# A change to a kernel

A Trainium2 kernel in Tile for eight cores. Each change is traced through the code before it is run; then its result is given, and at the end why.

## The inputs

From the reference program:

~~~python
kernel_name = 'mk_adaln_d1_jaxref_r8_2b9be3'
~~~

The reference program's inputs, by name, type and shape, before any split over the cores:

~~~text
L0_attn_x: bfloat16 [8, 512, 128]
L0_attn_Wq: bfloat16 [128, 128]
L0_attn_bq: bfloat16 [128]
L0_attn_Wk: bfloat16 [128, 128]
L0_attn_bk: bfloat16 [128]
L0_attn_Wv: bfloat16 [128, 128]
L0_attn_bv: bfloat16 [128]
L0_attn_Wp: bfloat16 [128, 128]
L0_attn_bp: bfloat16 [128]
L0_ffn_shared_gate: bfloat16 [256, 128]
L0_ffn_shared_up: bfloat16 [256, 128]
L0_ffn_shared_down: bfloat16 [128, 256]
L0_ffn_gate_w: bfloat16 [8, 128, 256]
L0_ffn_up_w: bfloat16 [8, 128, 256]
L0_ffn_down_w: bfloat16 [8, 256, 128]
L0_ffn_router_w: bfloat16 [8, 128]
L0_ffn_routing_bias: bfloat16 [8]
L0_c: bfloat16 [8, 128]
L0_wmod: bfloat16 [128, 768]
~~~

## The kernel

This version passes the check below.

~~~python
import numpy as np
import ml_dtypes
import concourse.bass as bass
import concourse.tile as tile
from concourse import mybir
from concourse.kernels.custom_comms.mesh import tile_mesh_allgather_device
BF = mybir.dt.bfloat16
FH = mybir.dt.float16
F32 = mybir.dt.float32
ALU = mybir.AluOpType
ACTF = mybir.ActivationFunctionType
ET = mybir.EngineType
AX = mybir.AxisListType
NH = 16
DH = 8
NE = 8
EPS = 1e-5
CHUNKS = ((0, 1), (2, 3))
def input_shard_spec():
    b = ("core_a", "core_b", "hbm")
    return {"L0_attn_x": (b, None, None), "L0_c": (b, None)}
def _consts():
    ident = np.eye(128, dtype=np.float32)
    hm = (np.arange(128)[:, None] // DH == np.arange(NH)[None, :]).astype(np.float32)
    iota = np.broadcast_to(np.arange(NE, dtype=np.float32)[None, :], (128, NE))
    b = np.concatenate([ident, hm, iota], axis=1).astype(ml_dtypes.bfloat16)
    return np.concatenate([ident.astype(np.float16).view(np.uint16), b.view(np.uint16)], axis=1).view(ml_dtypes.bfloat16)
def kernel(tc, ins, outs):
    nc = tc.nc
    out = outs[0]
    V, A, T, G = nc.vector, nc.scalar, nc.tensor, nc.gpsimd
    cst = nc.inline_tensor(_consts(), name="cst")
    with (
        tc.sbuf_pool(name="w", bufs=1) as wp,
        tc.sbuf_pool(name="s", bufs=2) as sp,
        tc.sbuf_pool(name="pt", bufs=3) as pp,
        tc.psum_pool(name="ps", bufs=3) as ps,
        tc.psum_pool(name="ps1", bufs=1) as ps1,
    ):
        x = wp.tile([128, 4, 128], BF, name="x")
        w4 = wp.tile([128, 4, 128], BF, name="w4")
        ct = wp.tile([128, 1], BF, name="ct")
        cs = wp.tile([128, 280], BF, name="cs")
        wmod = wp.tile([128, 768], BF, name="wmod")
        b4 = wp.tile([128, 4], BF, name="b4")
        rw = wp.tile([8, 128], BF, name="rw")
        rbb = wp.tile([128, 8], BF, name="rbb")
        gw = wp.tile([128, 9, 256], BF, name="gw")
        uw = wp.tile([128, 9, 256], BF, name="uw")
        dw = wp.tile([128, 9, 2, 128], BF, name="dw")
        sg = wp.tile([128, 2, 128], BF, name="sg")
        su = wp.tile([128, 2, 128], BF, name="su")
        sd = wp.tile([128, 256], BF, name="sd")
        S = nc.sync
        S.dma_start(out=x[:], in_=ins["L0_attn_x"][0].rearrange("(p j) c -> p j c", j=4))
        A.dma_start(out=ct[:], in_=ins["L0_c"].rearrange("a k -> k a"))
        G.dma_start(out=cs[:], in_=cst[:, :])
        A.dma_start(out=wmod[:], in_=ins["L0_wmod"][:, :])
        S.dma_start(out=w4[:, 0], in_=ins["L0_attn_Wq"][:, :])
        G.dma_start(out=w4[:, 1], in_=ins["L0_attn_Wk"][:, :])
        S.dma_start(out=w4[:, 2], in_=ins["L0_attn_Wv"][:, :])
        G.dma_start(out=w4[:, 3], in_=ins["L0_attn_Wp"][:, :])
        for i, n in enumerate(("bq", "bk", "bv", "bp")):
            S.dma_start(out=b4[:, i : i + 1], in_=ins["L0_attn_" + n][:].unsqueeze(1))
        identh = cs[:, 0:128].bitcast(FH)
        ident = cs[:, 128:256]
        hm = cs[:, 256:272]
        iota = cs[:, 272:280]
        mhalf = wp.tile([128, 4], F32, name="mhalf")
        G.memset(mhalf[:], -0.5)
        eb = wp.tile([128, 4], F32, name="eb")
        G.memset(eb[:], float(np.e))
        onesh = wp.tile([128, 128], FH, name="onesh")
        vaug = wp.tile([128, 4, NH, 9], FH, name="vaug")
        def ln_stats(src, nj, nm):
            st = wp.tile([128, nj, 6], F32, name="st" + nm)
            mv = wp.tile([128, nj, 2], F32, name="mv" + nm)
            for j in range(nj):
                V.bn_stats(st[:, j], src[:, j])
                V.bn_aggr(mv[:, j], st[:, j])
            rs = wp.tile([128, nj], F32, name="rs" + nm)
            V.tensor_scalar(rs[:], mv[:, :, 1], EPS, None, ALU.add)
            G.tensor_tensor(rs[:], rs[:], mhalf[:, 0:nj], ALU.pow)
            return mv, rs
        def ln_T(src, nj, mvrs, sc1, sh, nm, tp):
            mv, rs = mvrs
            xn = wp.tile([128, nj, 128], FH, name="xn" + nm)
            for j in range(nj):
                V.tensor_scalar(xn[:, j], src[:, j], mv[:, j, 0:1], rs[:, j : j + 1], ALU.subtract, ALU.mult)
            for j in range(nj):
                T.transpose(tp[:, j * 128 : (j + 1) * 128], xn[:, j], identh)
            hT = wp.tile([128, nj * 128], FH, name="hT" + nm)
            V.tensor_scalar(hT[:], tp[:, 0 : nj * 128], sc1, sh, ALU.mult, ALU.add)
            return hT
        e1 = wp.tile([128, 1], F32, name="e1")
        A.activation(e1[:], ct[:], ACTF.Exp, scale=-1.0)
        ln1 = ln_stats(x, 4, "1")
        V.tensor_scalar(e1[:], e1[:], 1.0, None, ALU.add)
        V.reciprocal(e1[:], e1[:])
        V.tensor_tensor(e1[:], ct[:], e1[:], ALU.mult)
        cT = wp.tile([128, 2], BF, name="cT")
        V.tensor_copy(cT[:, 0:1], e1[:])
        V.tensor_tensor(cT[:, 1:2], e1[:], cT[:, 0:1], ALU.subtract)
        mps = ps.tile([128, 2, 512], F32, name="mps", tag="S")
        for i in range(6):
            T.matmul(mps[:, 0, 2 * i : 2 * i + 2], wmod[:, i * 128 : (i + 1) * 128], cT[:], start=True, stop=True)
        mod = wp.tile([128, 6], F32, name="mod")
        V.tensor_reduce(mod[:], mps[:, 0, 0:12].rearrange("p (i z) -> p i z", z=2), AX.X, ALU.add)
        V.tensor_scalar(mod[:, 1::3], mod[:, 1::3], 1.0, None, ALU.add)
        sw = wp.tile([128, 4, 128], FH, name="sw")
        A.activation(sw[:, 0:2], w4[:, 0:2], ACTF.Sign)
        A.activation(sw[:, 2:4], w4[:, 2:4], ACTF.Sign)
        al = wp.tile([128, 4], F32, name="al")
        V.tensor_reduce(al[:, 0:2], w4[:, 0:2], AX.X, ALU.add, apply_absolute_value=True)
        V.tensor_scalar(al[:, 0:2], al[:, 0:2], 1.0 / 128, None, ALU.mult)
        bb = wp.tile([128, 4], F32, name="bb")
        V.tensor_copy(bb[:], b4[:])
        wT = wp.tile([128, 4, 128], FH, name="wT")
        wtp = ps.tile([128, 4, 512], FH, name="wtp", tag="S")
        for i in range(3):
            T.transpose(wtp[:, 0, i * 128 : (i + 1) * 128], sw[:, i], identh)
        A.copy(wT[:, 0:3].rearrange("p a b -> p (a b)"), wtp[:, 0, 0:384])
        tp1 = ps.tile([128, 2, 1024], FH, name="tp1", tag="S")
        hT = ln_T(x, 4, ln1, mod[:, 1:2], mod[:, 0:1], "1", tp1[:, 0])
        qk = ps.tile([128, 2, 512], F32, name="qk", tag="S")
        T.matmul(qk[:, 0], wT[:, 0], hT[:], start=True, stop=True)
        T.matmul(qk[:, 1], wT[:, 1], hT[:], start=True, stop=True)
        q = wp.tile([128, 512], FH, name="q")
        k = wp.tile([128, 512], FH, name="k")
        V.tensor_scalar(q[:], qk[:, 0], al[:, 0:1], bb[:, 0:1], ALU.mult, ALU.add)
        A.activation(k[:], qk[:, 1], ACTF.Identity, scale=al[:, 1:2], bias=bb[:, 1:2])
        vps = ps.tile([128, 2, 512], F32, name="vps", tag="S")
        for s in range(4):
            T.matmul(vps[:, 0, s * 128 : (s + 1) * 128], hT[:, s * 128 : (s + 1) * 128], wT[:, 2], start=True, stop=True)
        G.memset(vaug[:], 1.0)
        V.tensor_copy(vaug[:, :, :, 0:8], vps[:, 0].rearrange("p (s h d) -> p s h d", s=4, h=NH))
        qm = [wp.tile([128, NH, len(ch) * 128], FH, name="qm%d" % c) for c, ch in enumerate(CHUNKS)]
        scale = DH ** -0.5
        def mask_head(c, h):
            ch = CHUNKS[c]
            eng = V if (c == 0 and h < 2) or h % 2 == 0 else G
            eng.tensor_scalar(
                qm[c][:, h], q[:, ch[0] * 128 : (ch[-1] + 1) * 128], hm[:, h : h + 1], None, ALU.mult
            )
        def late_loads():
            S.dma_start(out=sg[:], in_=ins["L0_ffn_shared_gate"].rearrange("(p i) h -> p i h", i=2))
            S.dma_start(out=su[:], in_=ins["L0_ffn_shared_up"].rearrange("(p i) h -> p i h", i=2))
            S.dma_start(out=sd[:], in_=ins["L0_ffn_shared_down"][:, :])
            S.dma_start(out=rw[:], in_=ins["L0_ffn_router_w"][:, :])
            S.dma_start(out=rbb[:], in_=ins["L0_ffn_routing_bias"][:].partition_broadcast(128))
            S.dma_start(out=gw[:, 0:8], in_=ins["L0_ffn_gate_w"].rearrange("e h i -> h e i"))
            S.dma_start(out=uw[:, 0:8], in_=ins["L0_ffn_up_w"].rearrange("e h i -> h e i"))
            S.dma_start(out=dw[:, 0:8], in_=ins["L0_ffn_down_w"].rearrange("e (p i) h -> p e i h", i=2))
        late_loads()
        G.memset(onesh[:], 1.0)
        rwT = wp.tile([128, 8], BF, name="rwT")
        gbB = wp.tile([128, 128], F32, name="gbB")
        gabp = wp.tile([128, 2], F32, name="gabp")
        dga = wp.tile([128, 128], FH, name="dga")
        dgb = wp.tile([128, 128], FH, name="dgb")
        def late_prep():
            gg = mod[:, 2::3]
            s2 = wp.tile([128, 2], F32, name="s2")
            V.tensor_scalar(s2[:], gg, 0.0, 2.0, ALU.is_ge, ALU.mult)
            V.scalar_tensor_tensor(gg, gg, -1.0, gg, ALU.mult, ALU.max)
            V.tensor_scalar(gg, gg, 0.25, None, ALU.max)
            V.scalar_tensor_tensor(gg, s2[:], -1.0, gg, ALU.add, ALU.mult)
            V.tensor_reduce(al[:, 2:4], w4[:, 2:4], AX.X, ALU.add, apply_absolute_value=True)
            V.tensor_scalar(al[:, 2:4], al[:, 2:4], 1.0 / 128, None, ALU.mult)
            apg = wp.tile([128, 1], F32, name="apg")
            V.tensor_tensor(apg[:], al[:, 3:4], mod[:, 2:3], ALU.mult)
            V.tensor_scalar(sw[:, 3], sw[:, 3], apg[:], None, ALU.mult)
            V.tensor_tensor(gabp[:, 0:1], mod[:, 2:3], bb[:, 3:4], ALU.mult)
            V.tensor_scalar(gabp[:, 1:2], mod[:, 5:6], 0.5, None, ALU.mult)
            V.tensor_scalar(dga[:], identh, gabp[:, 0:1], None, ALU.mult)
            V.tensor_scalar(dgb[:], identh, gabp[:, 1:2], None, ALU.mult)
            t1 = ps1.tile([128, 1024], FH, name="t1", tag="m")
            T.transpose(t1[:, 0:128], sw[:, 3], identh)
            V.tensor_copy(wT[:, 3], t1[:, 0:128])
            t2 = ps1.tile([128, 512], F32, name="t2", tag="m")
            T.matmul(t2[:, 0:128], onesh[:], dgb[:], start=True, stop=True)
            V.tensor_copy(gbB[:], t2[:, 0:128])
            t3 = ps1.tile([128, 1024], BF, name="t3", tag="m")
            for i in range(2):
                T.transpose(t3[:, i * 128 : (i + 1) * 128], sg[:, i], ident)
                T.transpose(t3[:, 256 + i * 128 : 256 + (i + 1) * 128], su[:, i], ident)
                T.transpose(t3[:, 512 + i * 128 : 512 + (i + 1) * 128], sd[:, i::2], ident)
            T.transpose(t3[:, 768:776], rw[:], ident[0:8, 0:8])
            V.tensor_copy(gw[:, 8], t3[:, 0:256])
            V.tensor_copy(uw[:, 8], t3[:, 256:512])
            V.tensor_copy(dw[:, 8].rearrange("p i h -> p (i h)"), t3[:, 512:768])
            V.tensor_copy(rwT[:], t3[:, 768:776])
        def scale_down():
            for e in (8, 0, 1, 2, 3, 4, 5, 6, 7):
                G.tensor_tensor(dw[:, e], dw[:, e], gbB[:].unsqueeze(1).to_broadcast([128, 2, 128]), ALU.mult)
        def attention(c):
            nj = len(CHUNKS[c])
            hp = 4 // nj
            yps = ps1.tile([128, 512], F32, name="yps%d" % c, tag="y")
            y4 = yps[:, 0 : nj * 144].rearrange("p (j h e) -> p j h e", j=nj, h=NH)
            first = True
            for hg in range(NH // hp):
                for i in range(hp):
                    mask_head(c, hg * hp + i)
                for s2 in range(2):
                    Sp = ps.tile([128, 2, 512], F32, name="S", tag="S")
                    for b in range(2):
                        s = s2 * 2 + b
                        T.matmul(
                            Sp[:, b],
                            k[:, s * 128 : (s + 1) * 128],
                            qm[c][:, hp * hg : hp * hg + hp].rearrange("p h t -> p (h t)"),
                            start=True,
                            stop=True,
                        )
                    P = pp.tile([128, 2, hp, nj, 128], BF, name="P")
                    A.activation(P[:].rearrange("p a b c d -> p (a b c d)"), Sp[:].rearrange("p a b -> p (a b)"), ACTF.Exp, scale=scale)
                    for b in range(2):
                        s = s2 * 2 + b
                        for i in range(hp):
                            h = hp * hg + i
                            for j in range(nj):
                                last = hg == NH // hp - 1 and s == 3 and i == hp - 1 and j == nj - 1
                                T.matmul(y4[:, j, h], P[:, b, i, j], vaug[:, s, h], start=first, stop=last, skip_group_check=True)
                                first = False
            return y4
        def post(c, y4):
            nj = len(CHUNKS[c])
            j0 = CHUNKS[c][0]
            n = nj * 128
            rs = wp.tile([128, nj, NH], F32, name="ysum%d" % c)
            V.reciprocal(rs[:], y4[:, :, :, 8])
            yn = wp.tile([128, nj, 128], FH, name="yn%d" % c)
            V.tensor_tensor(
                yn[:].rearrange("p j (h d) -> p j h d", h=NH),
                y4[:, :, :, 0:8],
                rs[:].unsqueeze(3).to_broadcast([128, nj, NH, 8]),
                ALU.mult,
            )
            ytp = ps1.tile([128, 1024], FH, name="ytp%d" % c, tag="m")
            for j in range(nj):
                T.transpose(ytp[:, j * 128 : (j + 1) * 128], yn[:, j], identh)
            yT = wp.tile([128, n], FH, name="yT%d" % c)
            V.tensor_scalar(yT[:], ytp[:, 0:n], al[:, 2:3], bb[:, 2:3], ALU.mult, ALU.add)
            pps = ps1.tile([128, 4, 128], F32, name="pps%d" % c, tag="m")
            for j in range(nj):
                T.matmul(pps[:, j], ident, x[:, j0 + j], start=True, stop=False)
                T.matmul(pps[:, j], onesh[:], dga[:], start=False, stop=False)
                T.matmul(pps[:, j], yT[:, j * 128 : (j + 1) * 128], wT[:, 3], start=False, stop=True)
            x1 = wp.tile([128, nj, 128], F32, name="x1_%d" % c)
            mvrs = ln_stats(pps, nj, "2%d" % c)
            V.tensor_copy(x1[:], pps[:, 0:nj])
            tp = ps1.tile([128, 1024], FH, name="tp2_%d" % c, tag="m")
            h2T = ln_T(x1, nj, mvrs, mod[:, 4:5], mod[:, 3:4], "2%d" % c, tp)
            lps = ps1.tile([128, 512], F32, name="lps%d" % c, tag="m")
            for j in range(nj):
                T.matmul(lps[:, j * 8 : j * 8 + 8], h2T[:, j * 128 : (j + 1) * 128], rwT[:], start=True, stop=True)
            lg = wp.tile([128, nj, 8], F32, name="lg%d" % c)
            V.tensor_tensor(lg[:], lps[:, 0 : nj * 8].rearrange("p (j e) -> p j e", j=nj), rbb[:].unsqueeze(1).to_broadcast([128, nj, 8]), ALU.add)
            m8 = wp.tile([128, nj, 8], F32, name="m8_%d" % c)
            i8 = wp.tile([128, nj, 8], mybir.dt.uint32, name="i8_%d" % c)
            for j in range(nj):
                V.max(m8[:, j], lg[:, j])
            ng = wp.tile([128, nj, 2], F32, name="ng%d" % c)
            V.tensor_scalar(ng[:], m8[:, :, 0:2], -1.0, None, ALU.mult)
            ex = wp.tile([128, nj, 2], F32, name="ex%d" % c)
            G.tensor_tensor(
                ex[:].rearrange("p j z -> p (j z)"), eb[:, 0 : 2 * nj], ng[:].rearrange("p j z -> p (j z)"), ALU.pow
            )
            for j in range(nj):
                V.max_index(i8[:, j], m8[:, j], lg[:, j])
            i2 = wp.tile([128, nj, 2], F32, name="i2_%d" % c)
            V.tensor_copy(i2[:], i8[:, :, 0:2])
            V.tensor_scalar(ex[:], ex[:], 1.0, None, ALU.add)
            V.reciprocal(ex[:], ex[:])
            sm = wp.tile([128, nj], F32, name="sm%d" % c)
            V.tensor_tensor(sm[:], ex[:, :, 0], ex[:, :, 1], ALU.add)
            V.reciprocal(sm[:], sm[:])
            mn = wp.tile([128, nj, 2], F32, name="mn%d" % c)
            V.tensor_tensor(mn[:], ex[:], sm[:].unsqueeze(2).to_broadcast([128, nj, 2]), ALU.mult)
            w0 = wp.tile([128, nj, 8], FH, name="w0_%d" % c)
            w1 = wp.tile([128, nj, 8], FH, name="w1_%d" % c)
            for j in range(nj):
                V.tensor_scalar(w0[:, j], iota, i2[:, j, 0:1], mn[:, j, 0:1], ALU.is_equal, ALU.mult)
                V.tensor_scalar(w1[:, j], iota, i2[:, j, 1:2], mn[:, j, 1:2], ALU.is_equal, ALU.mult)
            V.tensor_tensor(w0[:], w0[:], w1[:], ALU.add)
            xs = wp.tile([128, 8, n], BF, name="xs%d" % c)
            ne = 4 // nj
            for g in range(8 // ne):
                bps = ps1.tile([128, ne, nj, 128], F32, name="bps", tag="m")
                for i in range(ne):
                    for j in range(nj):
                        e = g * ne + i
                        T.matmul(bps[:, i, j], w0[:, j, e : e + 1].to_broadcast([128, 128]), identh, start=True, stop=True)
                V.tensor_tensor(
                    xs[:, ne * g : ne * g + ne],
                    bps[:].rearrange("p e j t -> p e (j t)"),
                    h2T[:].unsqueeze(1).to_broadcast([128, ne, n]),
                    ALU.mult,
                )
            return x1, h2T, xs
        def ffn(c, x1, h2T, xs):
            nj = len(CHUNKS[c])
            n = nj * 128
            ne = 2 // nj
            order = [8] + list(range(8))
            units = [order[i : i + ne] for i in range(0, 9, ne)]
            hd = wp.tile([128, 9, 2, n], BF, name="hd%d" % c)
            for u, es in enumerate(units):
                m = len(es)
                gu = ps.tile([128, 2, ne, 2, n], F32, name="gu", tag="S")
                for a, e in enumerate(es):
                    for i in range(2):
                        if e == 8:
                            lg, lu = gw[:, 8, i * 128 : (i + 1) * 128], uw[:, 8, i * 128 : (i + 1) * 128]
                            ru = h2T[:]
                        else:
                            lg, lu = gw[:, e, i::2], uw[:, e, i::2]
                            ru = xs[:, e]
                        T.matmul(gu[:, 0, a, i], lg, h2T[:], start=True, stop=True)
                        T.matmul(gu[:, 1, a, i], lu, ru, start=True, stop=True)
                g_ap = gu[:, 0, 0:m].rearrange("p a i t -> p (a i t)")
                u_ap = gu[:, 1, 0:m].rearrange("p a i t -> p (a i t)")
                w = m * 2 * n
                h_ap = hd[:, u * ne : u * ne + m].rearrange("p a i t -> p (a i t)")
                th = sp.tile([128, 512], F32, name="th")
                A.activation(th[:, 0:w], g_ap, ACTF.Tanh, scale=0.5)
                sl = sp.tile([128, 512], BF, name="sl")
                V.scalar_tensor_tensor(sl[:, 0:w], th[:, 0:w], 1.0, g_ap, ALU.add, ALU.mult)
                V.tensor_tensor(h_ap, u_ap, sl[:, 0:w], ALU.mult)
            last = c == len(CHUNKS) - 1
            acc = ps1.tile([128, 4, 128], F32, name="acc%d" % c, tag="y" if last else "m")
            for u, e in enumerate(order):
                for i in range(2):
                    for j in range(nj):
                        T.matmul(
                            acc[:, j],
                            hd[:, u, i, j * 128 : (j + 1) * 128],
                            dw[:, e, i],
                            start=(u == 0 and i == 0 and j == 0),
                            stop=(u == 8 and i == 1 and j == nj - 1),
                            skip_group_check=True,
                        )
            ob = wp.tile([128, n], BF, name="ob%d" % c)
            V.tensor_tensor(ob[:], acc[:, 0:nj].rearrange("p j c -> p (j c)"), x1[:].rearrange("p j c -> p (j c)"), ALU.add)
            every = wp.tile([128, 8, n], BF, name="every%d" % c)
            tile_mesh_allgather_device(tc, every[:], ob[:], "R p f -> S p R f", replica_groups=[list(range(8))])
            j0 = CHUNKS[c][0]
            nc.sync.dma_start(
                out=out.rearrange("b (p j) c -> p b (j c)", j=4)[:, :, j0 * 128 : j0 * 128 + n],
                in_=every[:],
            )
        for c in range(len(CHUNKS)):
            y4 = attention(c)
            if c == 0:
                late_prep()
                scale_down()
            f = post(c, y4)
            ffn(c, *f)
~~~

## The check

Each version is built for the chip and then run in the instruction-level simulator with its race detector on. The run must end, and the outputs must be finite and agree with the reference within bounds. A version can fail by a data race, a semaphore race, a deadlock, NaN or inf, wrong values, a read of memory that it has not written, or a refusal by the build. The simulator fills memory that was never written with NaN and refuses most reads of bytes that still belong to an earlier tile. Tile gives a tile its slot at its first write; tiles of one tag take their slots in the order in which the code first writes them, while other ready work may be reordered; a deadlock over slots is found when the kernel is built.

## Change 1, to the kernel above

~~~diff
--- before.py
+++ after.py
@@ -15,7 +15,7 @@
 DH = 8
 NE = 8
 EPS = 1e-5
-CHUNKS = ((0, 1), (2, 3))
+CHUNKS = ((0, 1), (2,), (3,))
 def input_shard_spec():
     b = ("core_a", "core_b", "hbm")
     return {"L0_attn_x": (b, None, None), "L0_c": (b, None)}
@@ -51,32 +51,23 @@
         sg = wp.tile([128, 2, 128], BF, name="sg")
         su = wp.tile([128, 2, 128], BF, name="su")
         sd = wp.tile([128, 256], BF, name="sd")
+        mhalf = wp.tile([128, 4], F32, name="mhalf")
+        eb = wp.tile([128, 4], F32, name="eb")
+        onesh = wp.tile([128, 128], FH, name="onesh")
+        vaug = wp.tile([128, 4, NH, 9], FH, name="vaug")
+        e1 = wp.tile([128, 1], F32, name="e1")
+        dum = wp.tile([128, 1], F32, name="dum")
         S = nc.sync
-        S.dma_start(out=x[:], in_=ins["L0_attn_x"][0].rearrange("(p j) c -> p j c", j=4))
-        A.dma_start(out=ct[:], in_=ins["L0_c"].rearrange("a k -> k a"))
-        G.dma_start(out=cs[:], in_=cst[:, :])
-        A.dma_start(out=wmod[:], in_=ins["L0_wmod"][:, :])
-        S.dma_start(out=w4[:, 0], in_=ins["L0_attn_Wq"][:, :])
-        G.dma_start(out=w4[:, 1], in_=ins["L0_attn_Wk"][:, :])
-        S.dma_start(out=w4[:, 2], in_=ins["L0_attn_Wv"][:, :])
-        G.dma_start(out=w4[:, 3], in_=ins["L0_attn_Wp"][:, :])
-        for i, n in enumerate(("bq", "bk", "bv", "bp")):
-            S.dma_start(out=b4[:, i : i + 1], in_=ins["L0_attn_" + n][:].unsqueeze(1))
         identh = cs[:, 0:128].bitcast(FH)
         ident = cs[:, 128:256]
         hm = cs[:, 256:272]
         iota = cs[:, 272:280]
-        mhalf = wp.tile([128, 4], F32, name="mhalf")
-        G.memset(mhalf[:], -0.5)
-        eb = wp.tile([128, 4], F32, name="eb")
-        G.memset(eb[:], float(np.e))
-        onesh = wp.tile([128, 128], FH, name="onesh")
-        vaug = wp.tile([128, 4, NH, 9], FH, name="vaug")
         def ln_stats(src, nj, nm):
             st = wp.tile([128, nj, 6], F32, name="st" + nm)
             mv = wp.tile([128, nj, 2], F32, name="mv" + nm)
             for j in range(nj):
                 V.bn_stats(st[:, j], src[:, j])
+            for j in range(nj):
                 V.bn_aggr(mv[:, j], st[:, j])
             rs = wp.tile([128, nj], F32, name="rs" + nm)
             V.tensor_scalar(rs[:], mv[:, :, 1], EPS, None, ALU.add)
@@ -92,56 +83,97 @@
             hT = wp.tile([128, nj * 128], FH, name="hT" + nm)
             V.tensor_scalar(hT[:], tp[:, 0 : nj * 128], sc1, sh, ALU.mult, ALU.add)
             return hT
-        e1 = wp.tile([128, 1], F32, name="e1")
-        A.activation(e1[:], ct[:], ACTF.Exp, scale=-1.0)
-        ln1 = ln_stats(x, 4, "1")
-        V.tensor_scalar(e1[:], e1[:], 1.0, None, ALU.add)
-        V.reciprocal(e1[:], e1[:])
-        V.tensor_tensor(e1[:], ct[:], e1[:], ALU.mult)
-        cT = wp.tile([128, 2], BF, name="cT")
-        V.tensor_copy(cT[:, 0:1], e1[:])
-        V.tensor_tensor(cT[:, 1:2], e1[:], cT[:, 0:1], ALU.subtract)
-        mps = ps.tile([128, 2, 512], F32, name="mps", tag="S")
-        for i in range(6):
-            T.matmul(mps[:, 0, 2 * i : 2 * i + 2], wmod[:, i * 128 : (i + 1) * 128], cT[:], start=True, stop=True)
-        mod = wp.tile([128, 6], F32, name="mod")
-        V.tensor_reduce(mod[:], mps[:, 0, 0:12].rearrange("p (i z) -> p i z", z=2), AX.X, ALU.add)
-        V.tensor_scalar(mod[:, 1::3], mod[:, 1::3], 1.0, None, ALU.add)
-        sw = wp.tile([128, 4, 128], FH, name="sw")
-        A.activation(sw[:, 0:2], w4[:, 0:2], ACTF.Sign)
-        A.activation(sw[:, 2:4], w4[:, 2:4], ACTF.Sign)
-        al = wp.tile([128, 4], F32, name="al")
-        V.tensor_reduce(al[:, 0:2], w4[:, 0:2], AX.X, ALU.add, apply_absolute_value=True)
-        V.tensor_scalar(al[:, 0:2], al[:, 0:2], 1.0 / 128, None, ALU.mult)
-        bb = wp.tile([128, 4], F32, name="bb")
-        V.tensor_copy(bb[:], b4[:])
-        wT = wp.tile([128, 4, 128], FH, name="wT")
-        wtp = ps.tile([128, 4, 512], FH, name="wtp", tag="S")
-        for i in range(3):
-            T.transpose(wtp[:, 0, i * 128 : (i + 1) * 128], sw[:, i], identh)
-        A.copy(wT[:, 0:3].rearrange("p a b -> p (a b)"), wtp[:, 0, 0:384])
-        tp1 = ps.tile([128, 2, 1024], FH, name="tp1", tag="S")
-        hT = ln_T(x, 4, ln1, mod[:, 1:2], mod[:, 0:1], "1", tp1[:, 0])
-        qk = ps.tile([128, 2, 512], F32, name="qk", tag="S")
-        T.matmul(qk[:, 0], wT[:, 0], hT[:], start=True, stop=True)
-        T.matmul(qk[:, 1], wT[:, 1], hT[:], start=True, stop=True)
-        q = wp.tile([128, 512], FH, name="q")
-        k = wp.tile([128, 512], FH, name="k")
-        V.tensor_scalar(q[:], qk[:, 0], al[:, 0:1], bb[:, 0:1], ALU.mult, ALU.add)
-        A.activation(k[:], qk[:, 1], ACTF.Identity, scale=al[:, 1:2], bias=bb[:, 1:2])
-        vps = ps.tile([128, 2, 512], F32, name="vps", tag="S")
-        for s in range(4):
-            T.matmul(vps[:, 0, s * 128 : (s + 1) * 128], hT[:, s * 128 : (s + 1) * 128], wT[:, 2], start=True, stop=True)
-        G.memset(vaug[:], 1.0)
-        V.tensor_copy(vaug[:, :, :, 0:8], vps[:, 0].rearrange("p (s h d) -> p s h d", s=4, h=NH))
+        scale = DH ** -0.5
         qm = [wp.tile([128, NH, len(ch) * 128], FH, name="qm%d" % c) for c, ch in enumerate(CHUNKS)]
-        scale = DH ** -0.5
+        masked = set()
         def mask_head(c, h):
+            if (c, h) in masked:
+                return
+            masked.add((c, h))
             ch = CHUNKS[c]
-            eng = V if (c == 0 and h < 2) or h % 2 == 0 else G
+            eng = G if h % 4 == 3 and (c > 0 or h > 4) else V
             eng.tensor_scalar(
                 qm[c][:, h], q[:, ch[0] * 128 : (ch[-1] + 1) * 128], hm[:, h : h + 1], None, ALU.mult
             )
+        with tc.manual_schedule(engines={ET.Activation, ET.DVE, ET.Pool, ET.PE}):
+            S.dma_start(out=x[:], in_=ins["L0_attn_x"][0].rearrange("(p j) c -> p j c", j=4))
+            A.dma_start(out=ct[:], in_=ins["L0_c"].rearrange("a k -> k a"))
+            G.dma_start(out=cs[:], in_=cst[:, :])
+            S.dma_start(out=w4[:, 0], in_=ins["L0_attn_Wq"][:, :])
+            S.dma_start(out=w4[:, 1], in_=ins["L0_attn_Wk"][:, :])
+            S.dma_start(out=wmod[:], in_=ins["L0_wmod"][:, :])
+            G.dma_start(out=w4[:, 2], in_=ins["L0_attn_Wv"][:, :])
+            G.memset(mhalf[:], -0.5)
+            G.memset(eb[:], float(np.e))
+            G.memset(vaug[:, :, :, 8:9], 1.0)
+            G.memset(onesh[:], 1.0)
+            for i, n in enumerate(("bq", "bk", "bv", "bp")):
+                S.dma_start(out=b4[:, i : i + 1], in_=ins["L0_attn_" + n][:].unsqueeze(1))
+            S.dma_start(out=w4[:, 3], in_=ins["L0_attn_Wp"][:, :])
+            A.activation(e1[:], ct[:], ACTF.Exp, scale=-1.0)
+            mv1, rs1 = ln_stats(x, 4, "1")
+            V.tensor_scalar(e1[:], e1[:], 1.0, None, ALU.add)
+            V.reciprocal(e1[:], e1[:])
+            V.tensor_tensor(e1[:], ct[:], e1[:], ALU.mult)
+            cT = wp.tile([128, 2], BF, name="cT")
+            V.tensor_copy(cT[:, 0:1], e1[:])
+            V.tensor_tensor(cT[:, 1:2], e1[:], cT[:, 0:1], ALU.subtract)
+            sw = wp.tile([128, 4, 128], FH, name="sw")
+            A.activation(sw[:, 0:2], w4[:, 0:2], ACTF.Sign)
+            al = wp.tile([128, 4], F32, name="al")
+            V.tensor_reduce(al[:, 0:2], w4[:, 0:2], AX.X, ALU.add, apply_absolute_value=True)
+            V.tensor_scalar(al[:, 0:2], al[:, 0:2], 1.0 / 128, None, ALU.mult)
+            wT = wp.tile([128, 4, 128], FH, name="wT")
+            wtp = ps.tile([128, 4, 512], FH, name="wtp", tag="S")
+            for i in range(2):
+                T.transpose(wtp[:, 0, i * 128 : (i + 1) * 128], sw[:, i], identh)
+            A.copy(wT[:, 0:2].rearrange("p a b -> p (a b)"), wtp[:, 0, 0:256])
+            mps = ps.tile([128, 2, 512], F32, name="mps", tag="S")
+            for i in range(6):
+                T.matmul(mps[:, 0, 2 * i : 2 * i + 2], wmod[:, i * 128 : (i + 1) * 128], cT[:], start=True, stop=True)
+            mod = wp.tile([128, 6], F32, name="mod")
+            V.tensor_reduce(mod[:], mps[:, 0, 0:12].rearrange("p (i z) -> p i z", z=2), AX.X, ALU.add)
+            V.tensor_scalar(mod[:, 1::3], mod[:, 1::3], 1.0, None, ALU.add)
+            nm1 = wp.tile([128, 4], F32, name="nm1")
+            V.scalar_tensor_tensor(nm1[:], mv1[:, :, 0], -1.0, rs1[:], ALU.mult, ALU.mult)
+            xn = wp.tile([128, 4, 128], FH, name="xn")
+            for j in range(4):
+                if j % 2:
+                    A.activation(xn[:, j], x[:, j], ACTF.Identity, scale=rs1[:, j : j + 1], bias=nm1[:, j : j + 1])
+                else:
+                    V.tensor_scalar(xn[:, j], x[:, j], mv1[:, j, 0:1], rs1[:, j : j + 1], ALU.subtract, ALU.mult)
+            tp1 = ps.tile([128, 2, 1024], FH, name="tp1", tag="S")
+            for j in range(4):
+                T.transpose(tp1[:, j // 2, (j % 2) * 128 : (j % 2) * 128 + 128], xn[:, j], identh)
+            hT = wp.tile([128, 512], FH, name="hT")
+            V.tensor_scalar(hT[:, 0:256], tp1[:, 0, 0:256], mod[:, 1:2], mod[:, 0:1], ALU.mult, ALU.add)
+            A.activation(hT[:, 256:512], tp1[:, 1, 0:256], ACTF.Identity, scale=mod[:, 1:2], bias=mod[:, 0:1])
+            bb = wp.tile([128, 4], F32, name="bb")
+            G.tensor_copy(bb[:], b4[:])
+            q = wp.tile([128, 512], FH, name="q")
+            k = wp.tile([128, 512], FH, name="k")
+            kp = ps.tile([128, 2, 512], F32, name="kp", tag="S")
+            qp = ps.tile([128, 2, 512], F32, name="qp", tag="S")
+            T.matmul(kp[:, 0, 0:256], wT[:, 1], hT[:, 0:256], start=True, stop=True)
+            T.matmul(qp[:, 0, 0:256], wT[:, 0], hT[:, 0:256], start=True, stop=True)
+            T.matmul(kp[:, 1, 0:256], wT[:, 1], hT[:, 256:512], start=True, stop=True)
+            T.matmul(qp[:, 1, 0:256], wT[:, 0], hT[:, 256:512], start=True, stop=True)
+            A.activation(k[:, 0:256], kp[:, 0, 0:256], ACTF.Identity, scale=al[:, 1:2], bias=bb[:, 1:2])
+            V.tensor_scalar(q[:, 0:256], qp[:, 0, 0:256], al[:, 0:1], bb[:, 0:1], ALU.mult, ALU.add)
+            A.activation(k[:, 256:512], kp[:, 1, 0:256], ACTF.Identity, scale=al[:, 1:2], bias=bb[:, 1:2])
+            A.activation(sw[:, 2:4], w4[:, 2:4], ACTF.Sign)
+            for h in range(4):
+                mask_head(0, h)
+            V.tensor_scalar(q[:, 256:512], qp[:, 1, 0:256], al[:, 0:1], bb[:, 0:1], ALU.mult, ALU.add)
+        def make_v():
+            t0 = ps1.tile([128, 1024], FH, name="t0", tag="m")
+            for i in range(2):
+                T.transpose(t0[:, i * 128 : (i + 1) * 128], sw[:, 2 + i], identh)
+            V.tensor_copy(wT[:, 2:4].rearrange("p a b -> p (a b)"), t0[:, 0:256])
+            vps = ps1.tile([128, 512], F32, name="vps", tag="m")
+            for s in range(4):
+                T.matmul(vps[:, s * 128 : (s + 1) * 128], hT[:, s * 128 : (s + 1) * 128], wT[:, 2], start=True, stop=True)
+            V.tensor_copy(vaug[:, :, :, 0:8], vps[:].rearrange("p (s h d) -> p s h d", s=4, h=NH))
         def late_loads():
             S.dma_start(out=sg[:], in_=ins["L0_ffn_shared_gate"].rearrange("(p i) h -> p i h", i=2))
             S.dma_start(out=su[:], in_=ins["L0_ffn_shared_up"].rearrange("(p i) h -> p i h", i=2))
@@ -151,8 +183,6 @@
             S.dma_start(out=gw[:, 0:8], in_=ins["L0_ffn_gate_w"].rearrange("e h i -> h e i"))
             S.dma_start(out=uw[:, 0:8], in_=ins["L0_ffn_up_w"].rearrange("e h i -> h e i"))
             S.dma_start(out=dw[:, 0:8], in_=ins["L0_ffn_down_w"].rearrange("e (p i) h -> p e i h", i=2))
-        late_loads()
-        G.memset(onesh[:], 1.0)
         rwT = wp.tile([128, 8], BF, name="rwT")
         gbB = wp.tile([128, 128], F32, name="gbB")
         gabp = wp.tile([128, 2], F32, name="gabp")
@@ -169,31 +199,37 @@
             V.tensor_scalar(al[:, 2:4], al[:, 2:4], 1.0 / 128, None, ALU.mult)
             apg = wp.tile([128, 1], F32, name="apg")
             V.tensor_tensor(apg[:], al[:, 3:4], mod[:, 2:3], ALU.mult)
-            V.tensor_scalar(sw[:, 3], sw[:, 3], apg[:], None, ALU.mult)
+            wpg = wp.tile([128, 128], FH, name="wpg")
+            V.tensor_scalar(wpg[:], sw[:, 3], apg[:], None, ALU.mult)
             V.tensor_tensor(gabp[:, 0:1], mod[:, 2:3], bb[:, 3:4], ALU.mult)
             V.tensor_scalar(gabp[:, 1:2], mod[:, 5:6], 0.5, None, ALU.mult)
             V.tensor_scalar(dga[:], identh, gabp[:, 0:1], None, ALU.mult)
             V.tensor_scalar(dgb[:], identh, gabp[:, 1:2], None, ALU.mult)
             t1 = ps1.tile([128, 1024], FH, name="t1", tag="m")
-            T.transpose(t1[:, 0:128], sw[:, 3], identh)
+            T.transpose(t1[:, 0:128], wpg[:], identh)
             V.tensor_copy(wT[:, 3], t1[:, 0:128])
+            yield
             t2 = ps1.tile([128, 512], F32, name="t2", tag="m")
             T.matmul(t2[:, 0:128], onesh[:], dgb[:], start=True, stop=True)
             V.tensor_copy(gbB[:], t2[:, 0:128])
+            yield
             t3 = ps1.tile([128, 1024], BF, name="t3", tag="m")
             for i in range(2):
                 T.transpose(t3[:, i * 128 : (i + 1) * 128], sg[:, i], ident)
                 T.transpose(t3[:, 256 + i * 128 : 256 + (i + 1) * 128], su[:, i], ident)
                 T.transpose(t3[:, 512 + i * 128 : 512 + (i + 1) * 128], sd[:, i::2], ident)
             T.transpose(t3[:, 768:776], rw[:], ident[0:8, 0:8])
+            yield
             V.tensor_copy(gw[:, 8], t3[:, 0:256])
             V.tensor_copy(uw[:, 8], t3[:, 256:512])
             V.tensor_copy(dw[:, 8].rearrange("p i h -> p (i h)"), t3[:, 512:768])
             V.tensor_copy(rwT[:], t3[:, 768:776])
+            yield
+            scale_down()
         def scale_down():
             for e in (8, 0, 1, 2, 3, 4, 5, 6, 7):
                 G.tensor_tensor(dw[:, e], dw[:, e], gbB[:].unsqueeze(1).to_broadcast([128, 2, 128]), ALU.mult)
-        def attention(c):
+        def attention(c, res):
             nj = len(CHUNKS[c])
             hp = 4 // nj
             yps = ps1.tile([128, 512], F32, name="yps%d" % c, tag="y")
@@ -223,8 +259,9 @@
                                 last = hg == NH // hp - 1 and s == 3 and i == hp - 1 and j == nj - 1
                                 T.matmul(y4[:, j, h], P[:, b, i, j], vaug[:, s, h], start=first, stop=last, skip_group_check=True)
                                 first = False
-            return y4
-        def post(c, y4):
+                    yield
+            res.append(y4)
+        def post(c, y4, res):
             nj = len(CHUNKS[c])
             j0 = CHUNKS[c][0]
             n = nj * 128
@@ -240,6 +277,7 @@
             ytp = ps1.tile([128, 1024], FH, name="ytp%d" % c, tag="m")
             for j in range(nj):
                 T.transpose(ytp[:, j * 128 : (j + 1) * 128], yn[:, j], identh)
+            yield
             yT = wp.tile([128, n], FH, name="yT%d" % c)
             V.tensor_scalar(yT[:], ytp[:, 0:n], al[:, 2:3], bb[:, 2:3], ALU.mult, ALU.add)
             pps = ps1.tile([128, 4, 128], F32, name="pps%d" % c, tag="m")
@@ -247,16 +285,21 @@
                 T.matmul(pps[:, j], ident, x[:, j0 + j], start=True, stop=False)
                 T.matmul(pps[:, j], onesh[:], dga[:], start=False, stop=False)
                 T.matmul(pps[:, j], yT[:, j * 128 : (j + 1) * 128], wT[:, 3], start=False, stop=True)
+            yield
             x1 = wp.tile([128, nj, 128], F32, name="x1_%d" % c)
             mvrs = ln_stats(pps, nj, "2%d" % c)
             V.tensor_copy(x1[:], pps[:, 0:nj])
+            yield
             tp = ps1.tile([128, 1024], FH, name="tp2_%d" % c, tag="m")
             h2T = ln_T(x1, nj, mvrs, mod[:, 4:5], mod[:, 3:4], "2%d" % c, tp)
+            res.append((x1, h2T))
+            yield
             lps = ps1.tile([128, 512], F32, name="lps%d" % c, tag="m")
             for j in range(nj):
                 T.matmul(lps[:, j * 8 : j * 8 + 8], h2T[:, j * 128 : (j + 1) * 128], rwT[:], start=True, stop=True)
             lg = wp.tile([128, nj, 8], F32, name="lg%d" % c)
             V.tensor_tensor(lg[:], lps[:, 0 : nj * 8].rearrange("p (j e) -> p j e", j=nj), rbb[:].unsqueeze(1).to_broadcast([128, nj, 8]), ALU.add)
+            yield
             m8 = wp.tile([128, nj, 8], F32, name="m8_%d" % c)
             i8 = wp.tile([128, nj, 8], mybir.dt.uint32, name="i8_%d" % c)
             for j in range(nj):
@@ -271,6 +314,7 @@
                 V.max_index(i8[:, j], m8[:, j], lg[:, j])
             i2 = wp.tile([128, nj, 2], F32, name="i2_%d" % c)
             V.tensor_copy(i2[:], i8[:, :, 0:2])
+            yield
             V.tensor_scalar(ex[:], ex[:], 1.0, None, ALU.add)
             V.reciprocal(ex[:], ex[:])
             sm = wp.tile([128, nj], F32, name="sm%d" % c)
@@ -284,7 +328,9 @@
                 V.tensor_scalar(w0[:, j], iota, i2[:, j, 0:1], mn[:, j, 0:1], ALU.is_equal, ALU.mult)
                 V.tensor_scalar(w1[:, j], iota, i2[:, j, 1:2], mn[:, j, 1:2], ALU.is_equal, ALU.mult)
             V.tensor_tensor(w0[:], w0[:], w1[:], ALU.add)
+            yield
             xs = wp.tile([128, 8, n], BF, name="xs%d" % c)
+            res.append(xs)
             ne = 4 // nj
             for g in range(8 // ne):
                 bps = ps1.tile([128, ne, nj, 128], F32, name="bps", tag="m")
@@ -298,8 +344,11 @@
                     h2T[:].unsqueeze(1).to_broadcast([128, ne, n]),
                     ALU.mult,
                 )
-            return x1, h2T, xs
-        def ffn(c, x1, h2T, xs):
+                if g % 2:
+                    yield
+        def ffn(c, res):
+            x1, h2T = res[0]
+            xs = res[1]
             nj = len(CHUNKS[c])
             n = nj * 128
             ne = 2 // nj
@@ -328,6 +377,7 @@
                 sl = sp.tile([128, 512], BF, name="sl")
                 V.scalar_tensor_tensor(sl[:, 0:w], th[:, 0:w], 1.0, g_ap, ALU.add, ALU.mult)
                 V.tensor_tensor(h_ap, u_ap, sl[:, 0:w], ALU.mult)
+                yield
             last = c == len(CHUNKS) - 1
             acc = ps1.tile([128, 4, 128], F32, name="acc%d" % c, tag="y" if last else "m")
             for u, e in enumerate(order):
@@ -350,10 +400,25 @@
                 out=out.rearrange("b (p j) c -> p b (j c)", j=4)[:, :, j0 * 128 : j0 * 128 + n],
                 in_=every[:],
             )
-        for c in range(len(CHUNKS)):
-            y4 = attention(c)
-            if c == 0:
-                late_prep()
-                scale_down()
-            f = post(c, y4)
-            ffn(c, *f)
+        def late():
+            late_loads()
+            make_v()
+            yield
+            yield from late_prep()
+        def back(c, y4):
+            res = []
+            yield from post(c, y4, res)
+            yield from ffn(c, res)
+        bg = [late()]
+        def step():
+            for g in list(bg):
+                if next(g, 0) == 0:
+                    bg.remove(g)
+        with tc.manual_schedule(engines={ET.Activation}):
+            for c in range(len(CHUNKS)):
+                res = []
+                for _ in attention(c, res):
+                    step()
+                bg.insert(0, back(c, res[0]))
+            while bg:
+                step()
~~~

### Trace

1. The diff, hunk by hunk.
 - `CHUNKS` becomes `((0, 1), (2,), (3,))`, so nj is 2, 1, 1. This changes `qm`, `yps`, `every` and the `ne`/`hp` counts.
 - `mhalf`, `eb`, `onesh`, `vaug`, `e1` move up and `dum` is new. The loads move into a manual schedule block.
 - `ln_stats` splits its loop.
 - The prologue is rewritten: `wtp`, `mps`, `tp1`, `kp`, `qp` on tag "S"; `hT`, `q`, `k` in halves; `masked` guards `mask_head`.
 - `G.memset(vaug[:], 1.0)` becomes `G.memset(vaug[:, :, :, 8:9], 1.0)`. The V projection and the copy into `vaug[:, :, :, 0:8]` move into `make_v`, on tag "m".
 - `late_prep`, `attention`, `post`, `ffn` become generators with yields; `wpg` replaces the in-place scaling of `sw[:, 3]`.
 - The driver advances `bg` by `step()` between attention yields.

2. PSUM space. "S" has 3 buffers of two 2 KiB banks, so 6 banks. "m" and "y" on `ps1` with bufs=1 take one bank each, total 8. For nj = 1, `gu` is 2*2*2*128 = 1024 fp32, two banks; `bps` is 4*1*128 = 512 fp32, one bank. The sum fits exactly.

3. Can the prologue deadlock, with PE, Act, DVE and Pool all in written order? The "S" order is wtp, mps, tp1, kp, qp. kp needs wtp's slot, released by `A.copy(wT[:, 0:2]...)`, which stands before kp's matmuls and waits only on the two transposes. qp needs mps's slot, released by `V.tensor_reduce(mod[:], ...)`. The Act order Exp, Sign, copy, xn(1, 3), hT half, k halves needs `rs1` (Pool pow), `nm1` (DVE) and `bb` (Pool copy after the `b4` loads), all produced by earlier lines. No cycle.

4. Do two engines meet in one bank there? `tp1[:, 0]` is read by DVE and `tp1[:, 1]` by Act; each row is 1024 fp16 = 2 KiB, its own bank. `kp[:, 0]` and `kp[:, 1]` are also separate banks, so Act reading the first while PE writes the second is apart. The Trainium skill's PSUM page makes a collision a matter of bank and quadrant, and these banks differ.

5. New operand forms. `xn` on Act uses `scale=rs1[:, j:j+1], bias=nm1[:, j:j+1]`, [128,1] operands, giving (x - mean)*rs since nm1 = -mean*rs. `G.tensor_copy(bb[:], b4[:])` touches SBUF only. `mask_head` on `G` reads `q`, also SBUF. All legal.

6. The prologue masks heads 0 to 3 of chunk 0 from `q[:, 0:256]`, written just above. `masked` keeps attention from repeating them. Later heads read `q` after its second half in code order. Closed.

7. Who writes `vaug` before its first read? The writers are now exactly two: the memset of column 8, and `V.tensor_copy(vaug[:, :, :, 0:8], vps[:]...)` inside `make_v`. `make_v` has one caller, `late()`, after `late_loads()`. `bg = [late()]` only builds the generator; nothing in its body runs until `next`.

8. Driver, first trip by hand. `for _ in attention(c, res): step()` calls next on attention(0) first. With nj = 2, hp = 2: hg = 0 masks heads 0, 1 (already done); s2 = 0 writes `Sp` for s = 0, 1; Exp writes `P`; then for b = 0, 1, i = 0, 1, j = 0, 1 the body emits `T.matmul(y4[:, j, h], P[:, b, i, j], vaug[:, s, h], ...)`, eight matmuls. The `yield` stands at the level of the `for b` loops, after them. Only then does `step()` run and `late()` reach `make_v`.

9. Does dependency tracking repair that order? Tile tracks reads and writes in traced order. The eight matmuls are traced before the copy into columns 0:8, so the copy is a write after those reads and waits for them. The matmuls depend only on the column 8 memset. They read `vaug[:, 0, 0..1, 0:9]` and `vaug[:, 1, 0..1, 0:9]`: 9 columns, of which 8 have no writer. Reordering of ready work cannot place the copy ahead, since it would break that edge.

10. Could some earlier write cover those bytes? The old `G.memset(vaug[:], 1.0)` would have given finite values, but it is removed. `vaug` is a separately named tile in the bufs=1 pool `w`, with no initialising DMA. So fp16 elements 0 to 7 of the first four head blocks are unwritten when PE reads them. Filled with NaN, they would put NaN in `yps0` for heads 0 and 1. The second trip (s2 = 1, s = 2, 3) comes after `make_v`, as do middle and last trips, so only the first pass is affected.

11. Remaining places: tag "y". `yps1` is first written in attention(1) before post(0)'s reads of `yps0` are traced. Those DVE reads do not depend on `yps1`, and DVE is not in the main loop's manual set, so the release can come first. `acc2` follows `yps2` likewise.

12. Tag "m" with two back generators. `ytp1` is held across a yield while back(0) may write `bps`. The release of `ytp1` needs only DVE's `yT`, which does not depend on `bps`, so no cycle appears. `late()` takes six steps and ends within attention(0)'s 16, so `rwT` and `wT[:, 3]` are written before post(0).

13. The third `tile_mesh_allgather_device` call has its body left out, so nothing is concluded about it.

14. Forecast: step 8 is certain on every schedule and comes at the first y matmuls, ahead of anything in post or ffn. It is a read of never-written SBUF; NaN in `yps0` is its consequence, so the never-written read ranks first.

Verdict before the run: it reads memory that it has not written, or goes out of bounds (chance of passing: 3 in 100).

### Result

The version read memory that it had not written, or went out of bounds.

~~~text
concourse.bass_interp.WorkerFailure: Worker process crashed during simulation: 1 (exit code 1), 2 (exit code 1), 3 (exit code 1), 4 (exit code 1), 5 (exit code 1), 6 (exit code 1), 7 (exit code 1), 8 (exit code 1)
Worker 1 raised RuntimeError: Attempt to read data for sbuf tensor vaug_126 (id: 23) accessed memory that's partially uninitialized
(The other workers' errors are in this exception's `raised`, and on stderr.)
~~~

## Trying a fix

Step 8 found this fault: `vaug_126`, called partially uninitialized by worker 1, has only column 8 written when the first y matmuls read it. A repair must trace `make_v` before them; yielding after the Exp does so and leaves the written Activation order unchanged.

~~~diff
--- before.py
+++ after.py
@@ -252,4 +252,5 @@
                     P = pp.tile([128, 2, hp, nj, 128], BF, name="P")
                     A.activation(P[:].rearrange("p a b c d -> p (a b c d)"), Sp[:].rearrange("p a b -> p (a b)"), ACTF.Exp, scale=scale)
+                    yield
                     for b in range(2):
                         s = s2 * 2 + b
@@ -260,5 +261,4 @@
                                 T.matmul(y4[:, j, h], P[:, b, i, j], vaug[:, s, h], start=first, stop=last, skip_group_check=True)
                                 first = False
-                    yield
             res.append(y4)
         def post(c, y4, res):
~~~

The first `step()` now traces the copy into columns 0 to 7 before any y matmul, so those reads wait for it. Step counts stay 16, 8 and 8, and `post(0)` traces its reads of `yps0` before `yps1` is first written. Each `P` crosses one yield, but no background work needs its later matmuls. The remaining risk is a hidden fault in the interleaved tag "m" tiles or the third gather; it seems small. Chance of passing: 87 in 100.

The patched version passed the check.

The run bears out the fault and the cure: `make_v` is now traced before the first y matmul, and the hidden fault feared in tag "m" or the third gather did not show. It does not cover a chip, on which the patched version was not run. No line of the change is given up; background work is only traced ahead of each trip's y matmuls. Calling `step()` once before the chunk loop would be another place, untested.

## Why change 1 failed

The deciding rule comes from the code and Tile's traced-order dependencies: a copy traced after a read waits for that read and cannot supply it. The passing kernel was protected by `G.memset(vaug[:], 1.0)` and the copy, both traced before attention.

A chip would be harmed too (not run): these matmuls would consume whatever SBUF held instead of V, giving wrong attention sums.

The trace in hindsight. Step 8 decided it, with steps 7, 9 and 10, and they hold. So do the counts of eight matmuls in the first trip, six advances of `late()` and eight PSUM banks.

Both versions reached the simulator, so the slot-deadlock doubts of steps 3, 11 and 12 are settled as far as the build goes. The patched version also ran to the end with the interleaved tags and the third gather of step 13. Its traced order at tag "y" differs from the one in step 11: `post(0)` now traces its reads of `yps0` before `yps1` is first written.

To carry over. When setup work moves into a generator that a driver advances between another generator's yields, trace both generators `yield` by `yield` and check that every byte the consumer reads has a writer traced earlier, from the part before its first `yield` on, above all where a full memset was narrowed in the same change.
